# A change to a kernel

A Trainium2 kernel in Tile for eight cores. Each change is traced through the code before it is run; then its result is given, and at the end why.

## The inputs

From the reference program:

~~~python
kernel_name = 'mk_sandwich_d1_jaxref_r8_72153a'
~~~

The reference program's inputs, by name, type and shape, before any split over the cores:

~~~text
L0_attn_x: bfloat16 [2, 2048, 128]
L0_attn_wq: bfloat16 [128, 1024]
L0_attn_wk_down: bfloat16 [128, 64]
L0_attn_wv_down: bfloat16 [128, 64]
L0_attn_wk_up: bfloat16 [32, 128]
L0_attn_wv_up: bfloat16 [32, 128]
L0_attn_wo: bfloat16 [1024, 128]
L0_ffn_w1_w: bfloat16 [512, 128]
L0_ffn_w1_s: bfloat16 [512]
L0_ffn_w2_w: bfloat16 [512, 128]
L0_ffn_w2_s: bfloat16 [512]
L0_ffn_h1_w: bfloat16 [512, 512]
L0_ffn_h1_s: bfloat16 [512]
L0_ffn_h2_w: bfloat16 [512, 512]
L0_ffn_h2_s: bfloat16 [512]
L0_ffn_w3_w: bfloat16 [128, 512]
L0_ffn_w3_s: bfloat16 [128]
~~~

## The kernel

This version passes the check below. Parts that the changes do not touch are left out, as marked.

~~~python
import numpy as np
import concourse.bass as bass
import concourse.tile as tile
from concourse import mybir
from concourse.libnrt import PhysicalAddress, get_dma_mask_from_physical, logical_to_physical_core_id
ACT = mybir.ActivationFunctionType
ALU = mybir.AluOpType
F32 = mybir.dt.float32
BF16 = mybir.dt.bfloat16
EPS = 1e-5
SCALE = 128.0 ** -0.5
MASKED = -1e30
DEN_MIN, DEN_MAX = 1e-20, 1e20
def _mask(src, dst):
    return 0xFFFF if src == dst else get_dma_mask_from_physical(src, dst)
def _phys(arm, r):
    return logical_to_physical_core_id(arm.logical - arm.logical % 8 + r, arm.node_id_4)
def root_of(arm):
    dst = _phys(arm, 0)
    return PhysicalAddress.from_phys(dst, node_id=arm.node_id_4), _mask(_phys(arm, arm.logical % 8), dst)
def total_inc(arm):
    return sum(_mask(_phys(arm, r), _phys(arm, 0)).bit_count() for r in range(8))
def input_shard_spec():
    return {"L0_attn_x": ("core_a", None, None)}
def kernel(tc, ins, outs):
    nc = tc.nc
    V, S, G, PE = nc.vector, nc.scalar, nc.gpsimd, nc.tensor
    out = outs[0]
    x = ins["L0_attn_x"]
    import contextlib
    ENG = [mybir.EngineType.PE, mybir.EngineType.Activation, mybir.EngineType.DVE, mybir.EngineType.Pool, mybir.EngineType.SP]
    st = contextlib.ExitStack()
    with st:
        cp = st.enter_context(tc.sbuf_pool(name="const", bufs=1))
        wk = st.enter_context(tc.sbuf_pool(name="work", bufs=2))
        pp = st.enter_context(tc.sbuf_pool(name="probs", bufs=6))
        ps_stack = contextlib.ExitStack()
        ps_v = st.enter_context(tc.psum_pool(name="ps_v", bufs=1))
        ps_m = st.enter_context(tc.psum_pool(name="ps_m", bufs=3))
        ps_s = ps_stack.enter_context(tc.psum_pool(name="ps_s", bufs=2))
        def const(shape, dt, name):
            return cp.tile(shape, dt, name=name)
        def misc(shape, dt):
            return ps_m.tile(shape, dt, name="misc", tag="misc")
        x_sb = [const([128, 4, 128], BF16, f"x{j}") for j in range(4)]
        xv = x[0].rearrange("(j p c) d -> j p c d", j=4, p=128)
        wq_sb = const([128, 1024], BF16, "wq")
        wkd = const([128, 64], BF16, "wkd")
        wvd = const([128, 64], BF16, "wvd")
# ... lines 50 to 58 left out
        wn, sc = {}, {}
        for n in ("w1", "w2", "h1", "h2"):
            sc[n] = const([128, 4], BF16, f"{n}s")
            nc.sync.dma_start(out=sc[n][:], in_=ins[f"L0_ffn_{n}_s"].rearrange("(p t) -> p t", t=4))
# ... lines 63 to 67 left out
        nc.sync.dma_start(out=wo_sb[:], in_=ins["L0_attn_wo"].rearrange("(h e) d -> e h d", e=128))
        for n in ("w1", "w2", "h1", "h2"):
            src = ins[f"L0_ffn_{n}_w"]
            wn[n] = const([128, 4, src.shape[1]], BF16, f"{n}n")
            nc.sync.dma_start(out=wn[n][:], in_=src.rearrange("(p t) i -> p t i", t=4))
        w3n = const([128, 512], BF16, "w3n")
        nc.sync.dma_start(out=w3n[:], in_=ins["L0_ffn_w3_w"][:, :])
        order = tc.manual_schedule(engines={mybir.EngineType.PE, mybir.EngineType.Activation,
                                            mybir.EngineType.DVE, mybir.EngineType.Pool})
        order.__enter__()
        heat_ps = ps_v.tile([128, 512], F32, name="pv")
        def heat(k, n=512):
            for _ in range(k):
                PE.matmul(heat_ps[:, 0:n].rearrange("p (a q) -> p a q", q=128), lhsT=ident[:],
                          rhs=ident[:, None, :].to_broadcast([128, n // 128, 128]), start=True, stop=True)
        ident = const([128, 128], BF16, "ident")
        nhalf = const([128, 4], F32, "nhalf")
        epst = const([128, 1], F32, "epst")
# ... lines 86 to 88 left out
        KT = [const([128, 512], BF16, f"KT{j}") for j in range(4)]
        QT = [const([128, 4, 128], BF16, f"QT{j}") for j in range(4)]
        VL = [const([128, 4, 2, 33], BF16, f"VL{j}") for j in range(4)]
        dg = [[const([128, 2, 4, 128], BF16, f"dg{a}{t}") for t in range(4)] for a in range(2)]
        mask4 = const([128, 4, 4, 32], BF16, "mask4")
        mask = const([128, 4, 32], BF16, "mask")
        gat = const([128, 4, 8, 128], BF16, "gat")
        res = const([128, 4, 128], BF16, "res")
        den_ok = const([128, 4, 8], BF16, "den_ok")
        ones = const([128, 1], BF16, "ones")
        n_ok = const([1, 1], mybir.dt.int32, "n_ok")
        V.memset(ident[:], 1.0)
        V.memset(epst[:], EPS)
        S.activation(warm[:, 0:1], epst[:], ACT.Sqrt)
        G.affine_select(out=ident[:], in_=ident[:], compare_op=ALU.is_equal, fill=0.0,
                        base=0, pattern=[[-1, 128]], channel_multiplier=1)
        V.memset(mask4[:], 0.0)
# ... lines 106 to 111 left out
        def late_consts():
            G.memset(wqk[:].bitcast(F32), 0.0)
            for j in range(4):
                G.memset(VL[j][:, :, :, 32:33], 1.0)
            for cp_ in range(4):
                blk = mask4[32 * cp_:32 * cp_ + 32]
                G.affine_select(out=blk, in_=blk, compare_op=ALU.is_ge, fill=MASKED,
                                base=-cp_, pattern=[[1, 4], [0, 4], [4, 32]], channel_multiplier=-4)
        def late_memsets():
            for t in range(1, 4):
                G.memset(dg[1][t][:].bitcast(F32)[:, :, :, 0:16 * t], 0.0)
        def gat_memset(j):
            G.memset(gat[:, j].bitcast(F32), 0.0)
        wkuT = const([128, 32], BF16, "wkuT")
        wqT = const([128, 8, 128], BF16, "wqT")
        def wq_trans(hh):
            t = misc([128, 4, 128], BF16)
            for h in range(4):
                PE.transpose(t[:, h, :], wq_sb[:, (4 * hh + h) * 128:(4 * hh + h + 1) * 128], ident[:])
            S.copy(wqT[:, 4 * hh:4 * hh + 4, :], t[:])
        def wku_trans():
            t = misc([128, 512], BF16)
            PE.transpose(t[:, 0:32], wku[:], ident[0:32, 0:32])
            V.tensor_copy(wkuT[:], t[:, 0:32])
        def wqk_mm():
            t = misc([128, 2, 4, 32], F32)
            for h in range(8):
                PE.matmul(t[:, h // 4, h % 4, :], lhsT=wqT[:, h, :], rhs=wkuT[:], start=True, stop=True)
            S.copy(wqk[:, :, :, 0, :], t[:].rearrange("p g r l -> p r g l"))
        wvuT = const([128, 32], BF16, "wvuT")
        wvo = const([128, 2, 128], BF16, "wvo")
        def R(wait=1, d=0, p=0, a=0, g=0, s=0, need=()):
            return dict(wait=wait, d=d, p=p, a=a, g=g, s=s, need=need)
        done = set()
        def prep_wvo():
# ... lines 147 to 157 left out
            m = wk.tile([128, 2], F32, name="wvom")
# ... lines 159 to 164 left out
        wT = {n: const([128, 4, 128], BF16, f"{n}T") for n in ("w1", "w2", "w3")}
# ... lines 166 to 170 left out
        def scale_w(n, ts=range(4)):
            if n == "w3":
                G.tensor_tensor(dg3[:], ident[:], s3[:].to_broadcast([128, 128]), op=ALU.mult)
                G.memset(cen[:], -1.0 / 128)
                G.tensor_tensor(cen[:], cen[:], s3[:].to_broadcast([128, 128]), op=ALU.mult)
                return
            if n == "w2" and 0 in ts:
                G.tensor_scalar(w2sh[:], sc[n][:], 0.5, None, op0=ALU.mult)
            sv = w2sh if n == "w2" else sc[n]
            for t in ts:
                G.tensor_tensor(wn[n][:, t, :], wn[n][:, t, :], sv[:, t:t + 1].to_broadcast([128, wn[n].shape[2]]),
                                op=ALU.mult)
# ... lines 183 to 223 left out
        def rstd_of(var_ap, n, nm):
            r = wk.tile([128, n], F32, name=f"r_{nm}")
            e = wk.tile([128, n], F32, name=f"e_{nm}")
            V.tensor_scalar(e[:], var_ap, EPS, None, op0=ALU.add)
            G.tensor_tensor(r[:], e[:], nhalf[:, 0:n], op=ALU.pow)
            return r
# ... lines 230 to 235 left out
        def bn(j, cs):
            for c in cs:
                V.bn_stats(st0[j][:, c, :], x_sb[j][:, c, :])
        def aggr(j):
            for c in range(4):
                V.bn_aggr(mv0[j][:, c, :], st0[j][:, c, :])
        def sqrt_rstd(j):
            S.activation(r0[j][:], mv0[j][:, :, 1], ACT.Sqrt, bias=epst[:, 0:1])
        def norm(j):
            for c in range(4):
                V.tensor_scalar(xns[j][:, c, :], x_sb[j][:, c, :], mv0[j][:, c, 0:1], r0[j][:, c:c + 1],
                                op0=ALU.subtract, op1=ALU.mult)
        def trans(j):
            tp = misc([128, 4, 128], BF16)
            for c in range(4):
                PE.transpose(tp[:, c, :], xns[j][:, c, :], ident[:])
            return tp
        def put_xnT(j, tp):
            V.tensor_copy(xqTs[j][:], tp[:, bass.ds(cidx, 1), :].rearrange("p o q -> p (o q)"))
            V.tensor_copy(xnTs[j][:], tp[:].rearrange("d c (t p) -> d t c p", t=4))
        def kproj(j):
            kp = misc([128, 512], F32)
            PE.matmul(kp[:], lhsT=wk4[:].rearrange("p a b l -> p (a b l)"),
                      rhs=xnTs[j][:].rearrange("d t c p -> d (t c p)"), start=True, stop=True)
            return kp
        def qproj(j, split=False):
            qp = misc([128, 4, 128], F32)
            qb = misc([128, 4, 128], F32) if split else qp
            for r_ in range(4):
                PE.matmul((qp if r_ < 2 else qb)[:, r_, :], lhsT=wqk[:, r_].rearrange("p a b l -> p (a b l)"),
                          rhs=xqTs[j][:], start=True, stop=True)
            return qp, qb
        def put_qt(j, qp, qb):
            if qp is not qb:
                S.copy(QT[j][:, 2:4], qb[:, 2:4])
                V.tensor_copy(QT[j][:, 0:2], qp[:, 0:2])
            else:
                V.tensor_copy(QT[j][:], qp[:])
        def vproj(j):
            vp = misc([128, 4, 2, 32], F32)
            for t in range(4):
                PE.matmul(vp[:, t].rearrange("k g l -> k (g l)"), lhsT=xnTs[j][:, t].rearrange("d c p -> d (c p)"),
                          rhs=wvd[:], start=True, stop=True)
            return vp
        def put_vl(j, vp):
            V.tensor_copy(VL[j][:, :, :, 0:32], vp[:])
        def pool_rstd(j):
            e = wk.tile([128, 4], F32, name="e_ln0")
            V.tensor_scalar(e[:], mv0[j][:, :, 1], EPS, None, op0=ALU.add)
            G.tensor_tensor(r0[j][:], e[:], nhalf[:], op=ALU.pow)
        def norm_proj(j):
            for h in range(2):
                yield R(wait=0 if h else 1, d=450)
                for c in (2 * h, 2 * h + 1):
                    V.tensor_scalar(xns[j][:, c, :], x_sb[j][:, c, :], mv0[j][:, c, 0:1], r0[j][:, c:c + 1],
                                    op0=ALU.subtract, op1=ALU.mult)
            yield R(wait=2, p=264, s=1)
            tp = trans(j)
# ... lines 294 to 298 left out
            put_qt(j, *qq)
            done.add(("q", j))
            yield R(p=264, s=1)
            kp = kproj(j)
            yield R(d=600, s=-1)
            V.tensor_copy(KT[j][:], kp[:])
            done.add(("k", j))
            yield R(p=132, s=1)
            vp = vproj(j)
            yield R(d=335, s=-1)
            put_vl(j, vp)
            done.add(("v", j))
        x2s = [const([128, 128], F32, f"x2_{j}") for j in range(4)]
        xfT = [const([128, 128], BF16, f"xfT{j}") for j in range(4)]
        def stats(src, nm):
            s6 = wk.tile([128, 6], F32, name="s6")
            mv = wk.tile([128, 2], F32, name=f"mv{nm}")
            V.bn_stats(s6[:], src)
            V.bn_aggr(mv[:], s6[:])
            return mv, rstd_of(mv[:, 1:2], 1, nm)
        def post(j):
            on = ons[j]
            yield R(wait=2, p=132, s=1)
            tp = misc([128, 2, 128], BF16)
            for g in range(2):
                PE.transpose(tp[:, g, :], on[:, 4 * g:4 * g + 4, :].rearrange("q r l -> q (r l)"), ident[:])
            yield R(d=200, s=-1)
            onT = wk.tile([128, 2, 128], BF16, name="onT")
            V.tensor_copy(onT[:], tp[:])
            yield R(wait=2, p=132, s=1, need=("wvo",))
            ap_ = misc([128, 128], F32)
            for g in range(2):
                PE.matmul(ap_[:], lhsT=onT[:, g, :], rhs=wvo[:, g, :], start=(g == 0), stop=(g == 1))
            yield R(d=600, g=500)
            r = stats(ap_[:], "ln1")[1]
            yield R(wait=2, d=850, g=500, s=-1)
            V.scalar_tensor_tensor(x2s[j][:], ap_[:], r[:, 0:1],
                                   x_sb[j][:, bass.ds(cidx, 1), :].rearrange("p o d -> p (o d)"),
                                   op0=ALU.mult, op1=ALU.add)
            mv, r = stats(x2s[j][:], "ln2")
            yield R(wait=2, d=260)
            xf = wk.tile([128, 128], BF16, name="xf")
            V.tensor_scalar(xf[:], x2s[j][:], mv[:, 0:1], r[:, 0:1], op0=ALU.subtract, op1=ALU.mult)
            yield R(wait=2, p=66, s=1)
            tp = misc([128, 128], BF16)
            PE.transpose(tp[:], xf[:], ident[:])
            yield R(d=135, s=-1)
            V.tensor_copy(xfT[j][:], tp[:])
        hA = [const([128, 4, 128], BF16, f"hA{j}") for j in range(4)]
        def ffn1(j):
            yield R(wait=2, p=264, s=1, need=("w1",))
            pa = misc([128, 4, 128], F32)
            for t in range(4):
                PE.matmul(pa[:, t, :], lhsT=wT["w1"][:, t, :], rhs=xfT[j][:], start=True, stop=True)
            yield R(wait=2, a=480)
            th = wk.tile([128, 4, 128], F32, name="th")
            S.activation(th[:], pa[:], ACT.Tanh, scale=0.5)
            yield R(d=600, p=264, s=1, need=("w2",))
            u = wk.tile([128, 4, 128], F32, name="u")
            V.scalar_tensor_tensor(u[:], th[:], 1.0, pa[:], op0=ALU.add, op1=ALU.mult)
            pb = misc([128, 4, 128], F32)
            for t in range(4):
                PE.matmul(pb[:, t, :], lhsT=wT["w2"][:, t, :], rhs=xfT[j][:], start=True, stop=True)
            yield R(d=600, s=-2)
            V.tensor_tensor(hA[j][:], u[:], pb[:], op=ALU.mult)
        tail_pool = []
        def big():
            return tail_pool[0].tile([128, 4, 128], F32, name="big")
        hG = {}
        def hid_mm(n, j, src, ph):
            for to in range(4):
                for ti in range(4):
                    PE.matmul(ph[:, to, :], lhsT=wT[n][:, ti, to, :], rhs=src[:, ti, :],
                              start=(ti == 0), stop=(ti == 3))
        def hid_gelu(n, j, ph):
            hG[n, j] = wk.tile([128, 4, 128], BF16, name=f"g{n}")
            S.activation(hG[n, j][:], ph[:], ACT.Gelu)
        def out_mm(j):
            pf = misc([128, 128], F32)
            for ti in range(4):
                PE.matmul(pf[:], lhsT=hG["h2", j][:, ti, :], rhs=wT["w3"][:, ti, :], start=(ti == 0), stop=(ti == 3))
            return pf
        def out_stats(pf):
            return stats(pf[:], "ln3")[1]
        def out_res(j, pf, r):
            V.scalar_tensor_tensor(res[:, j, :], pf[:], r[:, 0:1], x2s[j][:], op0=ALU.mult, op1=ALU.add)
        def hid_split(n, src):
            pa, pb = big(), big()
            ph = [pa[:, 0, :], pa[:, 1, :], pb[:, 0, :], pb[:, 1, :]]
            def mm(to, ti):
                PE.matmul(ph[to], lhsT=wT[n][:, ti, to, :], rhs=src[:, ti, :],
                          start=(ti == 0 and to % 2 == 0), stop=(ti == 3), skip_group_check=True)
            for ti in range(2):
                for to in range(4):
                    mm(to, ti)
            for to in range(4):
                for ti in range(2, 4):
                    mm(to, ti)
            g = const([128, 4, 128], BF16, f"last{n}")
            S.activation(g[:, 0:2], pa[:, 0:2], ACT.Gelu)
            S.activation(g[:, 2:4], pb[:, 0:2], ACT.Gelu)
            return g
        def count_safe():
            t = misc([128, 512], F32)
            PE.matmul(t[0:1, 0:32], lhsT=ones[:], rhs=den_ok[:].rearrange("p j h -> p (j h)"), start=True, stop=True)
            f = wk.tile([1, 1], F32, name="n_okf")
            V.tensor_reduce(f[:], t[0:1, 0:32], axis=mybir.AxisListType.X, op=ALU.add)
            V.tensor_copy(n_ok[:], f[:])
        def shifted_layer(fb):
            def new(shape, dt, name):
                return fb.tile(shape, dt, name=name)
            QA, XA = new([128, 4, 4, 128], BF16, "QA"), new([128, 4, 128], BF16, "XA")
            MK, MQ = new([128, 7, 4, 128], BF16, "MK"), new([128, 7, 512], BF16, "MQ")
            mxm = new([128, 4, 128], BF16, "mxm")
            V.memset(MK[:, 0:4], 0.0)
            V.memset(MK[:, 4:7], MASKED)
            V.memset(MQ[:, 0:3], 0.0)
            V.memset(MQ[:, 4:7], MASKED)
            V.memset(mxm[:], 0.0)
            for j in range(4):
                V.tensor_copy(QA[:, j], QT[j][:])
                V.tensor_copy(XA[:, j], x_sb[j][:, bass.ds(cidx, 1), :].rearrange("p o d -> p (o d)"))
                for row in (32, 96):
                    V.memset(KT[j][row:row + 2], 1.0)
                if j:
                    V.memset(MK[:, 3, j, 0:32 * j], MASKED)
                V.tensor_copy(MK[:, 3, j, 32 * j:32 * j + 32], mask[:, 0])
            t = misc([128, 4, 128], BF16)
            for j in range(4):
                PE.transpose(t[:, j], MK[:, 3, j], ident[:])
            V.tensor_copy(MQ[:, 3], t[:].rearrange("q t k -> q (t k)"))
            def rstd(var, nm):
                r = new([128, 1], F32, nm)
                S.activation(r[:], var, ACT.Sqrt, bias=epst[:, 0:1])
                V.reciprocal(r[:], r[:])
                return r
            def moments(a, nm):
                s6, mv = new([128, 6], F32, "s" + nm), new([128, 2], F32, "m" + nm)
                V.bn_stats(s6[:], a)
                V.bn_aggr(mv[:], s6[:])
                return mv, rstd(mv[:, 1:2], "r" + nm)
            def mm4(ph, w, src):
                for to in range(4):
                    for ti in range(4):
                        PE.matmul(ph[:, to], lhsT=w[:, ti, to], rhs=src[:, ti], start=(ti == 0), stop=(ti == 3))
            with tc.For_i(0, 4) as j:
                Qj, Xj = new([128, 4, 128], BF16, "Qj"), new([128, 128], BF16, "Xj")
                V.tensor_copy(Qj[:], QA[:, bass.ds(j, 1)].rearrange("p o r q -> p (o r) q"))
                V.tensor_copy(Xj[:], XA[:, bass.ds(j, 1)].rearrange("p o d -> p (o d)"))
                MKj, MQj = new([128, 4, 4, 128], BF16, "MKj"), new([128, 4, 512], BF16, "MQj")
                V.tensor_copy(MKj[:], MK[:, bass.ds(3 - j, 4)])
                V.tensor_copy(MQj[:], MQ[:, bass.ds(3 - j, 4)])
                mxc = new([128, 8, 4], F32, "mxc")
                for g in range(2):
                    for r in range(4):
                        for k in range(4):
                            s = misc([128, 512], F32)
                            PE.matmul(s[:], lhsT=ident[:], rhs=MQj[:, k], start=True, stop=False)
                            PE.matmul(s[:], lhsT=Qj[64 * g:64 * g + 32, r], rhs=KT[k][64 * g:64 * g + 32, :],
                                      start=False, stop=True)
                            V.tensor_reduce(mxc[:, 4 * g + r, k:k + 1], s[:], axis=mybir.AxisListType.X, op=ALU.max)
                mx, rem = new([128, 8], F32, "mx"), new([128, 8], F32, "rem")
                hi, lo = new([128, 8], BF16, "hi"), new([128, 8], BF16, "lo")
                V.tensor_reduce(mx[:], mxc[:], axis=mybir.AxisListType.X, op=ALU.max)
                V.tensor_scalar(hi[:], mx[:], -1.0, None, op0=ALU.mult)
                V.tensor_tensor(rem[:], mx[:], hi[:], op=ALU.add)
                V.tensor_scalar(lo[:], rem[:], -1.0, None, op0=ALU.mult)
                for g in range(2):
                    V.tensor_copy(mxm[:, :, 64 * g + 32], hi[:, 4 * g:4 * g + 4])
                    V.tensor_copy(mxm[:, :, 64 * g + 33], lo[:, 4 * g:4 * g + 4])
                t = misc([128, 4, 128], F32)
                for r in range(4):
                    PE.matmul(t[:, r], lhsT=mxm[:, r], rhs=ident[:], start=True, stop=True)
                V.tensor_tensor(Qj[:], Qj[:], t[:], op=ALU.add)
                pvt = ps_v.tile([128, 512], F32, name="pv")
                pv = pvt[:, 0:264].rearrange("p (h e) -> p h e", h=8)
                for k in range(4):
                    for t in range(4):
                        P = pp.tile([128, 2, 4, 128], BF16, name="P")
                        for g in range(2):
                            s = big()
                            PE.matmul(s[:], lhsT=ident[:], rhs=MKj[:, k, t][:, None, :].to_broadcast([128, 4, 128]),
                                      start=True, stop=False)
                            PE.matmul(s[:], lhsT=KT[k][64 * g:64 * g + 64, t * 128:(t + 1) * 128],
                                      rhs=Qj[64 * g:64 * g + 64], start=False, stop=True)
                            S.activation(P[:, g], s[:], ACT.Exp, scale=SCALE)
                        for h in range(8):
                            PE.matmul(pv[:, h, :], lhsT=P[:, h // 4, h % 4, :], rhs=VL[k][:, t, h // 4, :],
                                      start=(k + t + h == 0), stop=(k + t == 6), skip_group_check=True)
                rc, on = new([128, 8], F32, "rcf"), new([128, 8, 32], BF16, "onf")
                V.reciprocal(rc[:], pv[:, :, 32])
                V.tensor_tensor(on[:], pv[:, :, 0:32], rc[:, :, None].to_broadcast([128, 8, 32]), op=ALU.mult)
                tp = misc([128, 2, 128], BF16)
                for g in range(2):
                    PE.transpose(tp[:, g, :], on[:, 4 * g:4 * g + 4, :].rearrange("q r l -> q (r l)"), ident[:])
                onT = new([128, 2, 128], BF16, "onTf")
                V.tensor_copy(onT[:], tp[:])
                ap_ = misc([128, 128], F32)
                for g in range(2):
                    PE.matmul(ap_[:], lhsT=onT[:, g, :], rhs=wvo[:, g, :], start=(g == 0), stop=(g == 1))
                r = moments(ap_[:], "a")[1]
                x2, xf = new([128, 128], F32, "x2f"), new([128, 128], BF16, "xff")
                V.scalar_tensor_tensor(x2[:], ap_[:], r[:, 0:1], Xj[:], op0=ALU.mult, op1=ALU.add)
                mv, r = moments(x2[:], "b")
                V.tensor_scalar(xf[:], x2[:], mv[:, 0:1], r[:, 0:1], op0=ALU.subtract, op1=ALU.mult)
                tp = misc([128, 128], BF16)
                PE.transpose(tp[:], xf[:], ident[:])
                xT = new([128, 128], BF16, "xTf")
                V.tensor_copy(xT[:], tp[:])
                pa, pb = big(), big()
                for t in range(4):
                    PE.matmul(pa[:, t], lhsT=wT["w1"][:, t], rhs=xT[:], start=True, stop=True)
                    PE.matmul(pb[:, t], lhsT=wT["w2"][:, t], rhs=xT[:], start=True, stop=True)
                th, h = new([128, 4, 128], F32, "thf"), new([128, 4, 128], BF16, "hf")
                S.activation(th[:], pa[:], ACT.Tanh, scale=0.5)
                V.scalar_tensor_tensor(th[:], th[:], 1.0, pa[:], op0=ALU.add, op1=ALU.mult)
                V.tensor_tensor(h[:], th[:], pb[:], op=ALU.mult)
                for n in ("h1", "h2"):
                    ph = big()
                    mm4(ph, wT[n], h)
                    S.activation(h[:], ph[:], ACT.Gelu)
                pf = misc([128, 128], F32)
                for ti in range(4):
                    PE.matmul(pf[:], lhsT=h[:, ti], rhs=wT["w3"][:, ti], start=(ti == 0), stop=(ti == 3))
                r = moments(pf[:], "c")[1]
                V.scalar_tensor_tensor(res[:, bass.ds(j, 1)].rearrange("p o d -> p (o d)"), pf[:], r[:, 0:1], x2[:],
                                       op0=ALU.mult, op1=ALU.add)
        steps = []
        for j in range(4):
            dt = [(j, j, t, True) for t in range(4)]
            ot = [(j, k, t, False) for k in range(j) for t in range(4)]
            seq = ot[:4] + [e for p in zip(dt, ot[4:8]) for e in p] + ot[8:] if j > 1 else ot + dt
            steps += [(*e, i == 0, i == len(seq) - 1) for i, e in enumerate(seq)]
        N = len(steps)
        sps, Ps, pvs, ons = {}, {}, {}, {}
        def emit_s(n):
            j, jk, t, diag, first, last = steps[n]
            q0 = 32 * t if diag else 0
            w = 4 * (128 - q0)
            sps[n] = ps_s.tile([128, 2, 512], F32, name="sps")
            if diag:
                for g in range(2):
                    PE.matmul(sps[n][:, g, 0:w].rearrange("k (r q) -> k r q", r=4)[:, :, 0:32], lhsT=ident[:],
                              rhs=mask[:], start=True, stop=False, skip_group_check=True)
            for g in range(2):
                PE.matmul(sps[n][:, g, 0:w], lhsT=KT[jk][64 * g:64 * g + 64, t * 128:(t + 1) * 128],
                          rhs=QT[j][64 * g:64 * g + 64, :, q0:128], start=not diag, stop=True,
                          skip_group_check=diag)
        def emit_exp(n):
            j, jk, t, diag, first, last = steps[n]
            q0 = 32 * t if diag else 0
            w = 4 * (128 - q0)
            P = dg[j % 2][t] if diag else pp.tile([128, 2, 4, 128], BF16, name="P")
            Ps[n] = P
            S.activation(P[:, :, :, q0:128], sps[n][:, :, 0:w].rearrange("k g (r q) -> k g r q", r=4),
                         ACT.Exp, scale=SCALE)
        def emit_pv(n):
            j, jk, t, diag, first, last = steps[n]
            if first:
                pvs[j] = ps_v.tile([128, 512], F32, name="pv")
            pvt = pvs[j]
            pv = pvt[:, 0:264].rearrange("p (h e) -> p h e", h=8)
            for h in range(8):
                g, r = h // 4, h % 4
                PE.matmul(pv[:, h, :], lhsT=Ps[n][:, g, r, :], rhs=VL[jk][:, t, g, :],
                          start=(first and h == 0), stop=last, skip_group_check=True)
            PE.matmul(pvt[:, 264:512], lhsT=ident[:], rhs=ident[:, None, 0:124].to_broadcast([128, 2, 124]),
                      start=False, stop=True, skip_group_check=True)
            if last:
                rc = wk.tile([128, 8], F32, name="rc")
                V.reciprocal(rc[:], pv[:, :, 32])
                on = const([128, 8, 32], BF16, f"on{j}")
                V.tensor_tensor(on[:], pv[:, :, 0:32], rc[:, :, None].to_broadcast([128, 8, 32]), op=ALU.mult)
                ons[j] = on
                big_enough = wk.tile([128, 8], BF16, name="big_enough")
                V.tensor_scalar(big_enough[:], pv[:, :, 32], DEN_MIN, None, op0=ALU.is_ge)
                V.scalar_tensor_tensor(den_ok[:, j], pv[:, :, 32], DEN_MAX, big_enough[:], op0=ALU.is_le, op1=ALU.mult)
        def run(g):
            for _ in g:
                pass
        def chain(*gs):
            for g in gs:
                yield from g
        def call(f, *a):
            f(*a)
            yield
        def blanks(k):
            for _ in range(k):
                yield
        def U(f, *a):
            return lambda: f(*a)
        late_consts()
        late_memsets()
# ... lines 592 to 648 left out
        SLOTS, SLACK = 3, 150
        chains = []
        load = dict(d=0, p=0, a=0, g=0)
        slots = [0, 0]
        def add(prio, gen, t):
            chains.append([prio, len(chains), gen, next(gen, None), t])
            chains.sort(key=lambda c: c[:2])
        def background(n, T):
            slots[0] -= slots[1]
            slots[1] = 0
            for c in list(chains):
                while c[3] is not None:
                    r = c[3]
                    if n < c[4] + r["wait"] or any(k not in done for k in r["need"]):
                        break
                    if c[0] and any(r[e] and load[e] > 0 and load[e] + r[e] > T + SLACK for e in "dpg"):
                        break
                    if r["s"] > 0 and slots[0] + r["s"] > SLOTS:
                        break
                    for e in "dpag":
                        load[e] += r[e]
                    if r["s"] > 0:
                        slots[0] += r["s"]
                    else:
                        slots[1] -= r["s"]
                    c[4] = n
                    c[3] = next(c[2], None)
                if c[3] is None:
                    chains.remove(c)
            T += load["a"]
            for e in "dpg":
                load[e] = max(0, load[e] - T)
            load["a"] = 0
        def post_ffn(j):
            yield from post(j)
            yield from ffn1(j)
        pending = []
        for n in range(N):
            j, jk, t, diag = steps[n][:4]
            pe = 300 + 60 + (320 - 53 * t if diag else 264)
            T = max(904 - (213 * t if diag else 0), pe + 100)
# ... lines 690 to 694 left out
            if n + 2 < N and n != 2:
                m = steps[n + 2]
                assert m[0] < 2 or ("q", m[0]) in done, (n, m)
                assert m[1] < 2 or ("k", m[1]) in done, (n, m)
                emit_s(n + 2)
            while pending and n >= pending[0] + (2 if steps[pending[0]][4] else 1):
                m = pending.pop(0)
                assert steps[m][1] < 2 or ("v", steps[m][1]) in done
                emit_pv(m)
                if steps[m][5]:
                    load["d"] += 600
                    add(1, post_ffn(steps[m][0]), n)
            pending.append(n)
            if n < 5:
                next(first, None)
            if n == 2:
                add(0, norm_proj(2), n)
                add(1, prep_wvo(), n)
                add(5, scale_all(), n)
            if n == 8:
                add(0, norm_proj(3), n)
                for i, w in enumerate(("w1", "w2", "h1", "h2", "w3")):
                    add(2 + i // 2, prep_ffn(w), n)
            background(n, T)
        print("left", [(c[0], c[3]) for c in chains])
        while chains:
            n += 1
            background(n, 900)
        ph = {}
        for j in range(2):
            ph[j] = misc([128, 4, 128], F32)
            hid_mm("h1", j, hA[j], ph[j])
        for m in pending:
            emit_pv(m)
        ps_stack.close()
        with tc.collective(replica_groups=[list(range(8))], shared_outs=[gat[:]], sems=4) as cc:
            tail_pool.append(st.enter_context(tc.psum_pool(name="ps_t", bufs=4)))
            def step(g):
                next(g, None)
            p3 = post(3)
            step(p3)
            hid_gelu("h1", 0, ph[0])
            hid_gelu("h1", 1, ph[1])
            ph[2] = big()
            hid_mm("h1", 2, hA[2], ph[2])
            step(p3)
            hid_gelu("h1", 2, ph[2])
            step(p3)
            step(p3)
            step(p3)
            q = {}
            for j in range(2):
                q[j] = big()
                hid_mm("h2", j, hG["h1", j], q[j])
                hid_gelu("h2", j, q[j])
            pf, r3 = {}, {}
            step(p3)
            pf[0] = out_mm(0)
            step(p3)
            r3[0] = out_stats(pf[0])
            run(p3)
            count_safe()
            pa = big()
            for t in range(4):
                PE.matmul(pa[:, t, :], lhsT=wT["w1"][:, t, :], rhs=xfT[3][:], start=True, stop=True)
            pb = big()
            for t in range(4):
                PE.matmul(pb[:, t, :], lhsT=wT["w2"][:, t, :], rhs=xfT[3][:], start=True, stop=True)
            th = wk.tile([128, 4, 128], F32, name="th")
            u = wk.tile([128, 4, 128], F32, name="u")
            for i in range(2):
                hs = slice(2 * i, 2 * i + 2)
                S.activation(th[:, hs], pa[:, hs], ACT.Tanh, scale=0.5)
            for i in range(2):
                hs = slice(2 * i, 2 * i + 2)
                V.scalar_tensor_tensor(u[:, hs], th[:, hs], 1.0, pa[:, hs], op0=ALU.add, op1=ALU.mult)
                V.tensor_tensor(hA[3][:, hs], u[:, hs], pb[:, hs], op=ALU.mult)
            out_res(0, pf[0], r3[0])
            q[2] = big()
            hid_mm("h2", 2, hG["h1", 2], q[2])
            hid_gelu("h2", 2, q[2])
            pf[1] = out_mm(1)
            r3[1] = out_stats(pf[1])
            g1 = hid_split("h1", hA[3])
            pf[2] = out_mm(2)
            out_res(1, pf[1], r3[1])
            r3[2] = out_stats(pf[2])
            hG["h2", 3] = hid_split("h2", g1)
            out_res(2, pf[2], r3[2])
            pf[3] = out_mm(3)
            r3[3] = out_stats(pf[3])
            out_res(3, pf[3], r3[3])
            order.__exit__(None, None, None)
            safe = nc.values_load(n_ok[0:1, 0:1], min_val=0, max_val=4096, engines=ENG)
            with tc.If(safe < 4096, preferred_fallthrough_block=False):
                with tc.sbuf_pool(name="shifted", bufs=1) as fb:
                    shifted_layer(fb)
            for j in range(4):
                for arm in tc.SwitchCoreId([mybir.EngineType.Pool]):
                    rank = arm.logical % 8
                    root, emask = root_of(arm)
                    cc.remote_dma(gat[:, j, rank, :], res[:, j, :], remote_sem=cc.sems[j],
                                  pid=root.pnc, routing_id=root.rid, dma_engine_mask=emask)
                    if rank == 0:
                        cc.wait_inc(cc.sems[j], total_inc(arm), acquire=[gat[:, j]])
            for j in range(4):
                nc.sync.dma_start(
                    out=out.rearrange("b (j i c) d -> j i b (c d)", j=4, i=128)[j],
                    in_=gat[:, j].rearrange("i (b c) d -> i b (c d)", b=2))
~~~

## The check

Each version is built for the chip and then run in the instruction-level simulator with its race detector on. The run must end, and the outputs must be finite and agree with the reference within bounds. A version can fail by a data race, a semaphore race, a deadlock, NaN or inf, wrong values, a read of memory that it has not written, or a refusal by the build. The simulator fills memory that was never written with NaN and refuses most reads of bytes that still belong to an earlier tile. Tile gives a tile its slot at its first write; tiles of one tag take their slots in the order in which the code first writes them, while other ready work may be reordered; a deadlock over slots is found when the kernel is built.

## Change 1, to the kernel above

~~~diff
--- before.py
+++ after.py
@@ -34,10 +34,9 @@
         cp = st.enter_context(tc.sbuf_pool(name="const", bufs=1))
         wk = st.enter_context(tc.sbuf_pool(name="work", bufs=2))
         pp = st.enter_context(tc.sbuf_pool(name="probs", bufs=6))
-        ps_stack = contextlib.ExitStack()
         ps_v = st.enter_context(tc.psum_pool(name="ps_v", bufs=1))
         ps_m = st.enter_context(tc.psum_pool(name="ps_m", bufs=3))
-        ps_s = ps_stack.enter_context(tc.psum_pool(name="ps_s", bufs=2))
+        ps_s = st.enter_context(tc.psum_pool(name="ps_s", bufs=2))
         def const(shape, dt, name):
             return cp.tile(shape, dt, name=name)
         def misc(shape, dt):
@@ -344,7 +343,8 @@
             PE.transpose(tp[:], xf[:], ident[:])
             yield R(d=135, s=-1)
             V.tensor_copy(xfT[j][:], tp[:])
-        hA = [const([128, 4, 128], BF16, f"hA{j}") for j in range(4)]
+        hA01 = const([128, 4, 2, 128], BF16, "hA01")
+        hA = [hA01[:, :, 0], hA01[:, :, 1]] + [const([128, 4, 128], BF16, f"hA{j}")[:] for j in (2, 3)]
         def ffn1(j):
             yield R(wait=2, p=264, s=1, need=("w1",))
             pa = misc([128, 4, 128], F32)
@@ -360,33 +360,25 @@
             for t in range(4):
                 PE.matmul(pb[:, t, :], lhsT=wT["w2"][:, t, :], rhs=xfT[j][:], start=True, stop=True)
             yield R(d=600, s=-2)
-            V.tensor_tensor(hA[j][:], u[:], pb[:], op=ALU.mult)
-        tail_pool = []
-        def big():
-            return tail_pool[0].tile([128, 4, 128], F32, name="big")
+            V.tensor_tensor(hA[j], u[:], pb[:], op=ALU.mult)
+            done.add(("hA", j))
         hG = {}
-        def hid_mm(n, j, src, ph):
-            for to in range(4):
-                for ti in range(4):
-                    PE.matmul(ph[:, to, :], lhsT=wT[n][:, ti, to, :], rhs=src[:, ti, :],
-                              start=(ti == 0), stop=(ti == 3))
-        def hid_gelu(n, j, ph):
-            hG[n, j] = wk.tile([128, 4, 128], BF16, name=f"g{n}")
-            S.activation(hG[n, j][:], ph[:], ACT.Gelu)
+        def two_banks():
+            return ps_s.tile([128, 2, 512], F32, name="sps")
         def out_mm(j):
             pf = misc([128, 128], F32)
             for ti in range(4):
-                PE.matmul(pf[:], lhsT=hG["h2", j][:, ti, :], rhs=wT["w3"][:, ti, :], start=(ti == 0), stop=(ti == 3))
+                PE.matmul(pf[:], lhsT=hG["h2", j][:, ti], rhs=wT["w3"][:, ti, :], start=(ti == 0), stop=(ti == 3))
             return pf
         def out_stats(pf):
             return stats(pf[:], "ln3")[1]
         def out_res(j, pf, r):
             V.scalar_tensor_tensor(res[:, j, :], pf[:], r[:, 0:1], x2s[j][:], op0=ALU.mult, op1=ALU.add)
         def hid_split(n, src):
-            pa, pb = big(), big()
-            ph = [pa[:, 0, :], pa[:, 1, :], pb[:, 0, :], pb[:, 1, :]]
+            ps = two_banks()[:].rearrange("p g (t q) -> p g t q", t=4)
+            ph = [ps[:, 0, 0], ps[:, 0, 1], ps[:, 1, 0], ps[:, 1, 1]]
             def mm(to, ti):
-                PE.matmul(ph[to], lhsT=wT[n][:, ti, to, :], rhs=src[:, ti, :],
+                PE.matmul(ph[to], lhsT=wT[n][:, ti, to, :], rhs=src[:, ti],
                           start=(ti == 0 and to % 2 == 0), stop=(ti == 3), skip_group_check=True)
             for ti in range(2):
                 for to in range(4):
@@ -395,9 +387,32 @@
                 for ti in range(2, 4):
                     mm(to, ti)
             g = const([128, 4, 128], BF16, f"last{n}")
-            S.activation(g[:, 0:2], pa[:, 0:2], ACT.Gelu)
-            S.activation(g[:, 2:4], pb[:, 0:2], ACT.Gelu)
-            return g
+            for i in range(2):
+                S.activation(g[:, 2 * i:2 * i + 2], ps[:, i, 0:2], ACT.Gelu)
+            return g[:]
+        def hid_pair(n, src):
+            ps = two_banks()[:].rearrange("p g (t s q) -> p g t s q", t=2, s=2)
+            g = const([128, 4, 2, 128], BF16, f"pair{n}")
+            hG[n, 0], hG[n, 1] = g[:, :, 0], g[:, :, 1]
+            hG[n, "pair"] = g[:]
+            for to in range(4):
+                for ti in range(4):
+                    PE.matmul(ps[:, to // 2, to % 2], lhsT=wT[n][:, ti, to, :], rhs=src[:, ti],
+                              start=(ti == 0), stop=(ti == 3))
+                    if ti == 1:
+                        yield
+                if to % 2:
+                    S.activation(g[:, to - 1:to + 1], ps[:, to // 2], ACT.Gelu)
+                yield
+        def hid_one(n, j, src, ph):
+            g = const([128, 4, 128], BF16, f"one{n}")
+            hG[n, j] = g[:]
+            for to in range(4):
+                for ti in range(4):
+                    PE.matmul(ph[:, to], lhsT=wT[n][:, ti, to, :], rhs=src[:, ti], start=(ti == 0), stop=(ti == 3))
+                if to == 3:
+                    S.activation(g[:], ph, ACT.Gelu)
+                yield
         def count_safe():
             t = misc([128, 512], F32)
             PE.matmul(t[0:1, 0:32], lhsT=ones[:], rhs=den_ok[:].rearrange("p j h -> p (j h)"), start=True, stop=True)
@@ -410,6 +425,7 @@
             QA, XA = new([128, 4, 4, 128], BF16, "QA"), new([128, 4, 128], BF16, "XA")
             MK, MQ = new([128, 7, 4, 128], BF16, "MK"), new([128, 7, 512], BF16, "MQ")
             mxm = new([128, 4, 128], BF16, "mxm")
+            HG, X2 = new([128, 4, 4, 128], BF16, "HG"), new([128, 4, 128], F32, "X2")
             V.memset(MK[:, 0:4], 0.0)
             V.memset(MK[:, 4:7], MASKED)
             V.memset(MQ[:, 0:3], 0.0)
@@ -475,13 +491,13 @@
                 for k in range(4):
                     for t in range(4):
                         P = pp.tile([128, 2, 4, 128], BF16, name="P")
+                        s = two_banks()
                         for g in range(2):
-                            s = big()
-                            PE.matmul(s[:], lhsT=ident[:], rhs=MKj[:, k, t][:, None, :].to_broadcast([128, 4, 128]),
+                            PE.matmul(s[:, g], lhsT=ident[:], rhs=MKj[:, k, t][:, None, :].to_broadcast([128, 4, 128]),
                                       start=True, stop=False)
-                            PE.matmul(s[:], lhsT=KT[k][64 * g:64 * g + 64, t * 128:(t + 1) * 128],
+                            PE.matmul(s[:, g], lhsT=KT[k][64 * g:64 * g + 64, t * 128:(t + 1) * 128],
                                       rhs=Qj[64 * g:64 * g + 64], start=False, stop=True)
-                            S.activation(P[:, g], s[:], ACT.Exp, scale=SCALE)
+                        S.activation(P[:].rearrange("k g r q -> k g (r q)"), s[:], ACT.Exp, scale=SCALE)
                         for h in range(8):
                             PE.matmul(pv[:, h, :], lhsT=P[:, h // 4, h % 4, :], rhs=VL[k][:, t, h // 4, :],
                                       start=(k + t + h == 0), stop=(k + t == 6), skip_group_check=True)
@@ -505,24 +521,31 @@
                 PE.transpose(tp[:], xf[:], ident[:])
                 xT = new([128, 128], BF16, "xTf")
                 V.tensor_copy(xT[:], tp[:])
-                pa, pb = big(), big()
+                ab = two_banks().rearrange("p g (t q) -> p g t q", t=4)
+                pa, pb = ab[:, 0], ab[:, 1]
                 for t in range(4):
                     PE.matmul(pa[:, t], lhsT=wT["w1"][:, t], rhs=xT[:], start=True, stop=True)
                     PE.matmul(pb[:, t], lhsT=wT["w2"][:, t], rhs=xT[:], start=True, stop=True)
                 th, h = new([128, 4, 128], F32, "thf"), new([128, 4, 128], BF16, "hf")
-                S.activation(th[:], pa[:], ACT.Tanh, scale=0.5)
-                V.scalar_tensor_tensor(th[:], th[:], 1.0, pa[:], op0=ALU.add, op1=ALU.mult)
-                V.tensor_tensor(h[:], th[:], pb[:], op=ALU.mult)
+                S.activation(th[:], pa, ACT.Tanh, scale=0.5)
+                V.scalar_tensor_tensor(th[:], th[:], 1.0, pa, op0=ALU.add, op1=ALU.mult)
+                V.tensor_tensor(h[:], th[:], pb, op=ALU.mult)
+                V.tensor_copy(hA[3], h[:])
                 for n in ("h1", "h2"):
-                    ph = big()
+                    ph = misc([128, 4, 128], F32)
                     mm4(ph, wT[n], h)
                     S.activation(h[:], ph[:], ACT.Gelu)
                 pf = misc([128, 128], F32)
                 for ti in range(4):
                     PE.matmul(pf[:], lhsT=h[:, ti], rhs=wT["w3"][:, ti], start=(ti == 0), stop=(ti == 3))
+                V.tensor_copy(HG[:, bass.ds(j, 1)].rearrange("p o t q -> p (o t) q"), h[:])
+                V.tensor_copy(X2[:, bass.ds(j, 1)].rearrange("p o d -> p (o d)"), x2[:])
                 r = moments(pf[:], "c")[1]
                 V.scalar_tensor_tensor(res[:, bass.ds(j, 1)].rearrange("p o d -> p (o d)"), pf[:], r[:, 0:1], x2[:],
                                        op0=ALU.mult, op1=ALU.add)
+            V.tensor_copy(x2s[2][:], X2[:, 2])
+            V.tensor_copy(x2s[3][:], X2[:, 3])
+            V.tensor_copy(hG["h2", 2], HG[:, 2])
         steps = []
         for j in range(4):
             dt = [(j, j, t, True) for t in range(4)]
@@ -720,44 +743,53 @@
         while chains:
             n += 1
             background(n, 900)
-        ph = {}
-        for j in range(2):
-            ph[j] = misc([128, 4, 128], F32)
-            hid_mm("h1", j, hA[j], ph[j])
+        pf, r3 = {}, {}
+        def filler():
+            yield from hid_pair("h1", hA01)
+            yield from hid_one("h1", 2, hA[2], misc([128, 4, 128], F32)[:])
+            yield from hid_pair("h2", hG["h1", "pair"])
+            pf[0] = out_mm(0)
+            yield
+            yield from hid_one("h2", 2, hG["h1", 2], ps_v.tile([128, 512], F32, name="pv")[:].rearrange(
+                "p (t q) -> p t q", t=4))
+            pf[1] = out_mm(1)
+            yield
+        fl = filler()
+        def fill(k):
+            for _ in range(k):
+                next(fl, None)
+        fill(3)
         for m in pending:
             emit_pv(m)
-        ps_stack.close()
+        while chains:
+            n += 1
+            background(n, 900)
+        fill(4)
         with tc.collective(replica_groups=[list(range(8))], shared_outs=[gat[:]], sems=4) as cc:
-            tail_pool.append(st.enter_context(tc.psum_pool(name="ps_t", bufs=4)))
-            def step(g):
-                next(g, None)
             p3 = post(3)
-            step(p3)
-            hid_gelu("h1", 0, ph[0])
-            hid_gelu("h1", 1, ph[1])
-            ph[2] = big()
-            hid_mm("h1", 2, hA[2], ph[2])
-            step(p3)
-            hid_gelu("h1", 2, ph[2])
-            step(p3)
-            step(p3)
-            step(p3)
-            q = {}
-            for j in range(2):
-                q[j] = big()
-                hid_mm("h2", j, hG["h1", j], q[j])
-                hid_gelu("h2", j, q[j])
-            pf, r3 = {}, {}
-            step(p3)
-            pf[0] = out_mm(0)
-            step(p3)
+            def step():
+                next(p3, None)
+            step()
+            step()
+            fill(1)
+            step()
+            fill(2)
+            step()
+            step()
+            count_safe()
+            fill(8)
+            step()
+            fill(5)
             r3[0] = out_stats(pf[0])
-            run(p3)
-            count_safe()
-            pa = big()
+            step()
+            fill(1)
+            step()
+            fill(1)
+            step()
+            ab = two_banks()[:].rearrange("p g (t q) -> p g t q", t=4)
+            pa, pb = ab[:, 0], ab[:, 1]
             for t in range(4):
                 PE.matmul(pa[:, t, :], lhsT=wT["w1"][:, t, :], rhs=xfT[3][:], start=True, stop=True)
-            pb = big()
             for t in range(4):
                 PE.matmul(pb[:, t, :], lhsT=wT["w2"][:, t, :], rhs=xfT[3][:], start=True, stop=True)
             th = wk.tile([128, 4, 128], F32, name="th")
@@ -765,38 +797,39 @@
             for i in range(2):
                 hs = slice(2 * i, 2 * i + 2)
                 S.activation(th[:, hs], pa[:, hs], ACT.Tanh, scale=0.5)
+            fill(30)
+            out_res(0, pf[0], r3[0])
             for i in range(2):
                 hs = slice(2 * i, 2 * i + 2)
                 V.scalar_tensor_tensor(u[:, hs], th[:, hs], 1.0, pa[:, hs], op0=ALU.add, op1=ALU.mult)
                 V.tensor_tensor(hA[3][:, hs], u[:, hs], pb[:, hs], op=ALU.mult)
-            out_res(0, pf[0], r3[0])
-            q[2] = big()
-            hid_mm("h2", 2, hG["h1", 2], q[2])
-            hid_gelu("h2", 2, q[2])
-            pf[1] = out_mm(1)
             r3[1] = out_stats(pf[1])
-            g1 = hid_split("h1", hA[3])
-            pf[2] = out_mm(2)
             out_res(1, pf[1], r3[1])
-            r3[2] = out_stats(pf[2])
-            hG["h2", 3] = hid_split("h2", g1)
-            out_res(2, pf[2], r3[2])
-            pf[3] = out_mm(3)
-            r3[3] = out_stats(pf[3])
-            out_res(3, pf[3], r3[3])
-            order.__exit__(None, None, None)
             safe = nc.values_load(n_ok[0:1, 0:1], min_val=0, max_val=4096, engines=ENG)
             with tc.If(safe < 4096, preferred_fallthrough_block=False):
                 with tc.sbuf_pool(name="shifted", bufs=1) as fb:
                     shifted_layer(fb)
-            for j in range(4):
+            def send(js, waits):
                 for arm in tc.SwitchCoreId([mybir.EngineType.Pool]):
                     rank = arm.logical % 8
                     root, emask = root_of(arm)
-                    cc.remote_dma(gat[:, j, rank, :], res[:, j, :], remote_sem=cc.sems[j],
-                                  pid=root.pnc, routing_id=root.rid, dma_engine_mask=emask)
+                    for j in js:
+                        cc.remote_dma(gat[:, j, rank, :], res[:, j, :], remote_sem=cc.sems[j],
+                                      pid=root.pnc, routing_id=root.rid, dma_engine_mask=emask)
                     if rank == 0:
-                        cc.wait_inc(cc.sems[j], total_inc(arm), acquire=[gat[:, j]])
+                        for j in waits:
+                            cc.wait_inc(cc.sems[j], total_inc(arm), acquire=[gat[:, j]])
+            send([0, 1], [])
+            g1 = hid_split("h1", hA[3])
+            pf[2] = out_mm(2)
+            r3[2] = out_stats(pf[2])
+            out_res(2, pf[2], r3[2])
+            hG["h2", 3] = hid_split("h2", g1)
+            pf[3] = out_mm(3)
+            r3[3] = out_stats(pf[3])
+            out_res(3, pf[3], r3[3])
+            send([2, 3], range(4))
+            order.__exit__(None, None, None)
             for j in range(4):
                 nc.sync.dma_start(
                     out=out.rearrange("b (j i c) d -> j i b (c d)", j=4, i=128)[j],
~~~

### Trace

**Step 1, the diff by hunk.**
- Pools: `ps_stack` goes; `ps_s` (2 slots of two banks) stays open to the end.
- `hA`: j=0,1 become interleaved views of `hA01`; 2 and 3 are stored as access patterns.
- `ffn1` writes `hA[j]` and adds `("hA", j)` to `done`.
- `big`, `hid_mm`, `hid_gelu` go; `two_banks` takes `ps_s` tiles under tag `sps`.
- `hid_split` uses one two-bank tile; new generators `hid_pair`, `hid_one`.
- `shifted_layer`: new `HG`, `X2`; scores in one `two_banks`; FFN in `ab` and `misc`; after the loop it writes `x2s[2]`, `x2s[3]`, `hG["h2", 2]`, and inside it `hA[3]`.
- Tail: a `filler` generator interleaves with `post(3)`; the `If` moves ahead of row blocks 2 and 3; `send` is split in two; `order.__exit__` moves after the sends.

**Step 2, PSUM space.** `ps_v` 1 bank, `ps_m` 3, `ps_s` 2 × 2 = 4. The sum is 8 banks of 2 KiB, exactly what the Trainium skill gives per partition. The former `ps_t` (4 banks) no longer exists, so nothing exceeds 8.

**Step 3, the filler by hand.** Each `to` in `hid_pair` yields twice, so a pair has 8 yields.
- `fill(3)`: to=0 both halves, to=1 first half. Then the pending `emit_pv` calls finish `ons[3]` and `den_ok[:, 3]`.
- `fill(4)`: to=1 second half with its Gelu, to=2 whole, to=3 first half.
- Two `step()` calls reach the transposes of `ons[3]`. `fill(1)`: to=3 second half and Gelu.
- `step()` copies `onT`; `fill(2)`: `hid_one` h1, to=0,1.
- Two steps: `ap_` matmuls, then its stats. `count_safe()`.
- `fill(8)`: `hid_one` to=2,3 and Gelu, then six yields of the h2 pair (to=0,1,2).
- `step()` writes `x2s[3]`. `fill(5)`: to=3 in two parts, `out_mm(0)`, then `hid_one` h2 to=0,1 in a `ps_v` tile.

`out_stats(pf[0])` follows, so `pf[0]` exists under that name. The next single fills do to=2 and to=3 with Gelu, and `fill(30)` emits `out_mm(1)` before `out_stats(pf[1])`. The generator arguments such as `hG["h1", "pair"]` are evaluated when reached, after the h1 pair has set them. Names hold.

**Step 4, do the `misc` slots deadlock under the fixed order?** Three slots. First writes in order: `tp`, `hid_one` h1's `ph`, `ap_`, the count tile, `pf[0]`, the second `tp`, `pf[1]`.
- The count tile needs `tp` freed; the `onT` copy stands earlier on VectorE.
- `pf[0]` needs a slot from `ph` (Gelu emitted in `fill(8)`), the count tile (reduced), or `ap_` (last read in the step that writes `x2s[3]`, before `fill(5)`).
- At `pf[1]` the live tiles are `pf[0]` and itself; `tp` is freed by the `xfT` copy.
Every release is earlier in program order than the write that needs it, so no cycle forms.

**Step 5, `sps` and `pv` slots.** `sps` tiles after the last score tiles, the fallback body's aside: h1 pair, h2 pair, `ab`, the two `hid_split` tiles. Each needs the tile two before it: the h2 pair waits on the final score's Exp, `ab` on the h1 pair's second Gelu, already emitted. The first `hid_split` follows the h2 pair's Gelu, and the second follows the multiplies from `ab`. The `pv` tile of `hid_one` h2 waits for `pvs[3]`, whose last readers are in the final `emit_pv`. That closes too.

**Step 6, `has_written` bits.** In `hid_pair`, one bank holds two groups of 256 columns, `start` at ti=0, each group finished before the next starts. Interleaved matmuls go to other banks, and a cleared bit leaves finished data in place. In `hid_split` the bank's first matmul is to=0 (or 2) with `start`; to=1 (or 3) finds clear bits, overwrites, then accumulates. Offsets are 128-column pieces within one bank each. The `hid_one` sequence is likewise group after group. Values are sound.

**Step 7, shapes and operands.** `src[:, ti]` from `hA01` is [128, 2, 128], 256 moving columns, and `ps[:, to // 2, to % 2]` is [128, 2, 128]. The Gelu copies [128, 2, 2, 128] to the same. `hG["h2", 0][:, ti]` is a [128, 128] slice with unit step. In the fallback, a [128, 512] output meets a [128, 4, 128] moving operand; the score matmul in `emit_s` has that same form at t=0. Exp reads [128, 2, 512] over two banks, as `emit_exp` does. VectorE takes at most one PSUM input: `pa` with `th`, `pb` with `u`. One oddity is `two_banks().rearrange(` without `[:]`; a tensor's own `rearrange` is the documented form, though whether a tile object offers it is not shown by another line.

**Step 8, does the late fallback keep rows 2 and 3 right?** If taken, the loop writes `hA[3]` each trip, leaving j=3, and `HG[:, 2]` goes to `hG["h2", 2]`, with `X2[:, 2]` and `X2[:, 3]` into `x2s`. After the `If`, `hid_split("h1", hA[3])` and `out_mm(2)` read exactly those, and `res` 2 and 3 are recomputed to the fallback's numbers. Rows 0 and 1 of `res` are fixed before `send([0, 1], [])`. If not taken, `x2s[3]` and `hA[3]` come from the tail. Both paths agree.

**Step 9, work tiles.** `wk` has two slots per name. `r_ln3`: `out_res(0)` reads `r3[0]` before `r3[1]` is made; `r3[2]` comes after `out_res(1)`. `th` and `u` are single here. Growth in `const` is two pairs at 2 KiB and two singles at 1 KiB, against 4 KiB removed from `wk`: small.

**Step 10, sends and semaphores.** Four semaphores, one per j; each rank sends one DMA per j and rank 0 waits once for `total_inc` on each, with `acquire` on `gat[:, j]`. Full counts on separate semaphores satisfy the Trainium skill's warning about two DMAs sharing one. `send([0, 1], [])` reads `res` 0 and 1 while VectorE writes columns 2 and 3: disjoint bytes. The waits stand last on the Pool queue, after the `pow` operations for rows 2 and 3, so rank 0 does not block its own sends. Each final store from `gat` follows its acquire.

**Step 11, control flow inside the manual order.** `If`, `For_i` and two core switches now lie before `order.__exit__`. In the loop body in program order, PE writes a score tile, ACT exponentiates, PE consumes `P`; `misc` tiles are each read before the third successor. No cycle appears. Whether the builder takes such blocks under `manual_schedule` is not shown; no printed line refuses it.

**Step 12, weighing.** No printed line yields a race, a starved slot or a wrong value. The riskiest new access is PE's write into the reused `pv` and `sps` slots under fixed order, closed by the final `emit_pv` readers and the Gelus emitted earlier. What remains is a possible builder refusal of the tile `rearrange` or of control flow in the manual region. The forecast is a pass.

Verdict before the run: it passes the check (chance of passing: 70 in 100).

### Result

The version passed the check.

## Why change 1 passed

A near version deadlocked:

~~~text
concourse.bass_interp.DeadlockException: Deadlock detected!
Tile misc_1531 (needed by I-1492, BassTileConditionalBlock from kernel.py::811) is waiting for a slot of tag 'misc' (without tag= or offset=, a tile's tag is its name) of pool 'ps_m' (bufs=3); only 1 of that tag's slots is held (by misc_1459), but this control-flow block can't start until as many are free as its body uses.
If the tiles on a line above must be live at the same time, raise bufs= for their tag or give some of them another tag.
Core 0, ins I-2049, BassTileSwitchBlock from kernel.py::815 deadlocked waiting for instruction I-2044, InstTensorScalarPtr from kernel.py::544 to complete in instruction I-2049
[cut]
~~~

From that version to this one:

~~~diff
--- before.py
+++ after.py
@@ -755,6 +755,4 @@
             pf[1] = out_mm(1)
             yield
-            pf[2] = out_mm(2)
-            yield
         fl = filler()
         def fill(k):
@@ -812,5 +810,5 @@
                 with tc.sbuf_pool(name="shifted", bufs=1) as fb:
                     shifted_layer(fb)
-            def send(js):
+            def send(js, waits):
                 for arm in tc.SwitchCoreId([mybir.EngineType.Pool]):
                     rank = arm.logical % 8
@@ -820,8 +818,9 @@
                                       pid=root.pnc, routing_id=root.rid, dma_engine_mask=emask)
                     if rank == 0:
-                        for j in js:
+                        for j in waits:
                             cc.wait_inc(cc.sems[j], total_inc(arm), acquire=[gat[:, j]])
-            send([0, 1])
+            send([0, 1], [])
             g1 = hid_split("h1", hA[3])
+            pf[2] = out_mm(2)
             r3[2] = out_stats(pf[2])
             out_res(2, pf[2], r3[2])
@@ -830,5 +829,5 @@
             r3[3] = out_stats(pf[3])
             out_res(3, pf[3], r3[3])
-            send([2, 3])
+            send([2, 3], range(4))
             order.__exit__(None, None, None)
             for j in range(4):
~~~

The easiest place to break is entry to `with tc.If(safe < 4096`. The message states the rule: a control-flow block "can't start until as many are free as its body uses". The fallback body uses tag `misc`, which has 3 slots, and the message shows that one held slot is already too many.

In the near version the filler ran `pf[2] = out_mm(2)` before the `If`. Its readers, `r3[2] = out_stats(pf[2])` and `out_res(2, pf[2], r3[2])`, stood after it. The held `misc_1459` must be that tile: every other `misc` tile first written before the `If` has its last reader before it. The `If` waits for its slot, while the slot waits for readers behind the `If`. The switch waiting on I-2044 likely follows from this, since that write to `res` belongs to the fallback body.

Here `pf[2] = out_mm(2)` stands after `send([0, 1], [])`. `pf[0]` and `pf[1]` end at `out_res(0, pf[0], r3[0])` and `out_res(1, pf[1], r3[1])`, both before the `If`. The `ab`, pair and `pv` tiles also have their last readers before it.

The moved line also makes row 2 read `hG["h2", 2]` after the fallback rewrites it; the early copy would have been stale (not run).

The changed `wait_inc` lists do not bear on this deadlock: the calls name `gat[:, j]`, no `misc` tile.

On a chip. No chip run of this version is shown, and a pass in the simulator leaves that open.

The trace in hindsight. The forecast was right, but its reasons miss the nearest risk. Step 4 clears `misc` up to `pf[1]`, and step 11 checks the body's reuse. Neither counts what is held when the `If` starts, which is where the near version stuck.

Step 10 is false in "The waits stand last on the Pool queue"; its conclusion, "so rank 0 does not block its own sends", holds, but not for that reason. These `cc.wait_inc` calls lack `block_collective=True`, so they themselves put 0 waits on Pool, and later uses of `gat[:, j]` are ordered behind the counts.

The yield counts, the 8 banks and the work-tile sizes recount correctly.

The pass settles step 7's doubt about `two_banks().rearrange(` and step 11's about control flow under `manual_schedule`, both left open as unknown builder behaviour.

To carry over. When a Tile change moves an `If` into a fixed order or moves work across it, count for each tag its body uses the tiles first written before the block and still read or written after it that the body itself does not use; as the message puts it, the block "can't start until as many are free as its body uses".
